# A change to a kernel

A Trainium2 kernel in Tile. Each change is traced through the code before it is run; then its result is given, and at the end why.

## The inputs

The reference program's inputs, by name, type and shape:

~~~text
x: float32 [8, 128, 64, 64]
L0_conv_off_w: float32 [27, 128, 3, 3]
L0_conv_off_b: float32 [27]
L0_conv_w: float32 [128, 128, 3, 3]
L0_conv_b: float32 [128]
L0_conv_gamma: float32 [128]
L0_conv_beta: float32 [128]
L1_conv_gate_w: float32 [4, 128]
L1_conv_gate_b: float32 [4]
L1_conv_gate_bias: float32 [4]
L1_conv_expert_w: float32 [4, 128, 128, 3, 3]
L1_conv_expert_b: float32 [4, 128]
L1_conv_shared_w: float32 [128, 128, 3, 3]
L1_conv_shared_b: float32 [128]
~~~

## The kernel

This version passes the check below. Parts that the changes do not touch are left out, as marked.

~~~python
from contextlib import ExitStack
import concourse.bass as bass
import concourse.tile as tile
from concourse import mybir
from concourse._compat import with_exitstack
from concourse.masks import make_identity
F32 = mybir.dt.float32
I32 = mybir.dt.int32
AF = mybir.ActivationFunctionType
ALU = mybir.AluOpType
AX = mybir.AxisListType
PSUM = bass.MemoryType.PSUM
DRAM = bass.MemoryType.DRAM
P = 128
H = W = 64
HW = H * W
HP = WP = H + 2
TAPS = 9
NT = HW // P
CH = 512
NCH = HW // CH
TPC = CH // P
TH = NT // 2
NQ = HP * WP // P
TQ = 4
MARGIN = WP + 1
NE = 4
TOPK = 2
GN_EPS = 1e-5
BN_EPS = 1e-5
REACH = 2
NR = 2 * REACH + 1
T = 4
Q = T + 2 * REACH
HALF = Q * Q
NCOL = 15
NROW = H // T
NB = NROW // 2
GT = 3
NGR = NCOL // GT
EVEN = (NCOL + 1) // 2
M = 3 * T
WB = W + 2
ROWPAD = REACH
NQI = H + 2 * ROWPAD
XSTEP = TAPS * T
YSTEP = TAPS * W
GROW = NR * YSTEP
BLOCK = "block"
OFF_AT = 16
XROW = (NCOL + 1) * T * XSTEP
PLANE = 3 * WB
ROW = 3 * PLANE
# ... lines 54 to 72 left out
):
    nc = tc.nc
    B = x.shape[0]
    const = ctx.enter_context(tc.tile_pool(name="const", bufs=1))
    small = ctx.enter_context(tc.tile_pool(name="small", bufs=2))
    dram = ctx.enter_context(tc.tile_pool(name="dram", bufs=1, space=DRAM))
    gsel = const.tile([P, 32, 4], F32, name="gsel")
# ... lines 80 to 89 left out
    nhalf = const.tile([P, 1], F32, name="nhalf")
    nc.gpsimd.memset(nhalf, -0.5)
    db_sb = const.tile([P, 1], F32, name="db_sb")
    gamma_sb = const.tile([P, 1], F32, name="gamma_sb")
    beta_sb = const.tile([P, 1], F32, name="beta_sb")
    ydram = [dram.tile([P, HW], F32, name=f"yd{b}") for b in range(B)]
    ymv = const.tile([P, 2], F32, name="ymv")
    def rsqrt(dst, var, eps):
        ve = small.tile([P, 1], F32, name="ve")
        nc.vector.tensor_scalar(ve, var, eps, None, ALU.add)
        nc.gpsimd.tensor_tensor(dst, ve, nhalf, ALU.pow)
    def group_affine(ps_s, stats, scale=None, shift=None):
        mv = small.tile([P, 2], F32, name="mv")
        nc.vector.bn_aggr(mv, stats)
        pm = ps_s.tile([P, 4], F32, name="pm", tag="pss")
        nc.tensor.matmul(pm[:, 0:1], lhsT=gsel, rhs=mv[:, 0:1], start=True, stop=True)
        d = small.tile([P, 1], F32, name="d")
        nc.vector.tensor_tensor(d, mv[:, 0:1], pm[:, 0:1], ALU.subtract)
        e = small.tile([P, 1], F32, name="e")
        nc.vector.scalar_tensor_tensor(e, d, d, mv[:, 1:2], ALU.mult, ALU.add)
        pv = ps_s.tile([P, 4], F32, name="pv", tag="pss")
        nc.tensor.matmul(pv[:, 0:1], lhsT=gsel, rhs=e, start=True, stop=True)
        gm = small.tile([P, 1], F32, name="gm")
        nc.vector.tensor_tensor(gm, mv[:, 0:1], d, ALU.subtract)
        if scale is None:
            scale = small.tile([P, 1], F32, name="scale")
            shift = small.tile([P, 1], F32, name="shift")
        rsqrt(scale, pv[:, 0:1], GN_EPS)
        nc.vector.scalar_tensor_tensor(shift, gm, -1.0, scale, ALU.mult, ALU.mult)
        pooled = small.tile([P, 1], F32, name="pooled")
        nc.vector.tensor_tensor(pooled, d, scale, ALU.mult)
        return scale, shift, pooled
    def clear_border(t):
        nc.gpsimd.memset(t[:, 0, :], 0.0)
        nc.gpsimd.memset(t[:, HP - 1, :], 0.0)
        nc.gpsimd.memset(t[:, 1 : HP - 1, 0:1], 0.0)
        nc.gpsimd.memset(t[:, 1 : HP - 1, WP - 1 : WP], 0.0)
    def padded(pool, name):
        t = pool.tile([P, HP, WP], F32, name=name)
        clear_border(t)
        return t
    rowwise = [dram.tile([27, H, W], F32, name=f"rowwise{b}") for b in range(B)]
    colwise = [dram.tile([3, 3, 4, W, H // 4], F32, name=f"colwise{b}") for b in range(B)]
    tables_y, tables_x = (
        [dram.tile([n], F32, name=f"tab{a}{i}") for i in range(2)]
# ... lines 135 to 137 left out
    steps = const.tile([P, NR], F32, name="steps")
    for r in range(NR):
        nc.gpsimd.memset(steps[:, r : r + 1], float(REACH - r))
    ones_r = const.tile([P, 1], F32, name="ones_r")
# ... lines 142 to 144 left out
    most = const.tile([P, B], F32, name="most")
    pads = [const.tile([P, NQI, W], F32, name=f"pad{i}") for i in range(2)]
    count_i = const.tile([1, 1], I32, name="count_i")
    def dense():
        with ExitStack() as st:
            st.enter_context(tc.manual_schedule())
            a1 = st.enter_context(tc.tile_pool(name="d1", bufs=1))
            a2 = st.enter_context(tc.tile_pool(name="d2", bufs=2))
            a3 = st.enter_context(tc.tile_pool(name="d3", bufs=2))
            a6 = st.enter_context(tc.tile_pool(name="d6", bufs=5))
            ps_c = st.enter_context(tc.tile_pool(name="ps_c", bufs=1, space=PSUM))
            ps_q = st.enter_context(tc.tile_pool(name="ps_q", bufs=3, space=PSUM))
            ps_y = st.enter_context(tc.tile_pool(name="ps_y", bufs=1, space=PSUM))
            picked = a1.tile([P, EVEN, 2, Q, Q], F32, name="picked")
# ... lines 159 to 161 left out
            offw_sb = a1.tile([P, TAPS, 32], F32, name="offw_sb")
            nc.gpsimd.memset(offw_sb[:, :, 27:32], 0.0)
            offu_sb = [a1.tile([P, 3, 32], F32, name=f"offu_sb{i}") for i in range(2)]
            offv_sb = a1.tile([P, 3, 32], F32, name="offv_sb")
# ... lines 166 to 168 left out
            offb_sb = a1.tile([P, 1], F32, name="offb_sb")
            nc.gpsimd.memset(offb_sb, 0.0)
            ident = a1.tile([P, P], F32, name="ident")
# ... lines 172 to 176 left out
            nudge = a1.tile([P, 2], F32, name="nudge")
# ... lines 178 to 186 left out
            place_i = a1.tile([P, 3], I32, name="place_i")
            place = a1.tile([P, 3], F32, name="place")
            beside = a1.tile([P, 1], F32, name="beside")
# ... lines 190 to 203 left out
            combos = [a1.tile([P, H // 2, W], F32, name=f"combo{i}") for i in range(2)]
# ... lines 205 to 210 left out
            x_wts = [a1.tile([P, XROW], F32, name=f"xwts{i}") for i in range(3)]
# ... lines 212 to 214 left out
            y_wts = [a1.tile([P, T, 3, W, 3], F32, name=f"ywts{i}") for i in range(3)]
            samples = [a1.tile([P, 31, 3, WB], F32, name=f"samples{i}") for i in range(2)]
            dw_sb = a1.tile([P, TAPS, P], F32, name="dw_sb")
            ystats = a1.tile([P, B, NB + 1, 6], F32, name="ystats")
            ymvs = a1.tile([P, B, 2], F32, name="ymvs")
            count_f = a1.tile([1, 1], F32, name="count_f")
            nc.scalar.activation(count_f, nhalf[0:1], AF.Sigmoid)
            xts, ss, late = {}, {}, []
            bands = [(b, j) for b in range(B) for j in range(NB)]
            def pause(n):
                for _ in range(n):
                    yield
            def load_quarter(b, q):
                if b >= B:
                    return
                rows = slice(16 * q, 16 * q + 16)
                nc.sync.dma_start(
                    out=pads[b % 2][:, ROWPAD + 16 * q : ROWPAD + 16 * q + 16],
                    in_=x[b].rearrange("c (h w) -> c h w", w=W)[:, rows],
                )
            def chunks(b):
                return [
                    pads[b % 2][:, ROWPAD + 8 * c : ROWPAD + 8 * c + 8].rearrange(
                        "p h w -> p (h w)"
                    )
                    for c in range(NCH)
                ]
            means = {}
            def statistics(b):
                if b >= B:
                    return
                stats = small.tile([P, NCH, 6], F32, name="stats")
                for c, part in enumerate(chunks(b)):
                    nc.vector.bn_stats(stats[:, c, :], part)
                    if c == NCH - 1:
                        means[b] = small.tile([P, 2], F32, name="mv")
                        nc.vector.bn_aggr(means[b], stats)
                    yield
            def tables(b):
# ... lines 254 to 256 left out
                part = chunks(b)
                mv = means.pop(b)
                yield BLOCK
                pm = ps_c.tile([P, CH], F32, name="pm", tag="pc")
                nc.tensor.matmul(pm[:, 0:1], lhsT=gsel, rhs=mv[:, 0:1], start=True, stop=True)
                yield from pause(2 if b < 2 else 5)
                d = small.tile([P, 1], F32, name="d")
                nc.vector.tensor_tensor(d, mv[:, 0:1], pm[:, 0:1], ALU.subtract)
                ev = small.tile([P, 1], F32, name="e")
                nc.vector.scalar_tensor_tensor(ev, d, d, mv[:, 1:2], ALU.mult, ALU.add)
                gm = small.tile([P, 1], F32, name="gm")
                nc.vector.tensor_tensor(gm, mv[:, 0:1], d, ALU.subtract)
                yield BLOCK
                pv = ps_c.tile([P, CH], F32, name="pv", tag="pc")
                nc.tensor.matmul(pv[:, 0:1], lhsT=gsel, rhs=ev, start=True, stop=True)
                yield from pause(2)
                ve = small.tile([P, 1], F32, name="ve")
# ... lines 274 to 277 left out
                scale = small.tile([P, 1], F32, name="scale")
                nc.gpsimd.tensor_tensor(scale, ve, nhalf, ALU.pow)
                yield from pause(8 if b < 2 else 4)
                shift = small.tile([P, 1], F32, name="shift")
                nc.vector.scalar_tensor_tensor(shift, gm, -1.0, scale, ALU.mult, ALU.mult)
                yield
                for c in range(NCH):
                    if c in (0, 2, 4, 6) and (b or c < 6):
                        nc.scalar.activation(
                            part[c], part[c], AF.Identity, bias=shift, scale=scale
                        )
                    else:
# ... lines 290 to 292 left out
                om = a1.tile([P, 2, HW // 4], F32, name="om", tag="om")
# ... lines 294 to 297 left out
                def combine(j):
# ... lines 299 to 302 left out
                    for half in range(2):
# ... lines 304 to 307 left out
                        n = H // 4
                        (nc.vector if b or j == 1 or half == 0 else nc.gpsimd).tensor_tensor(
                            combo_of[j][:, half * n : half * n + n], *rows, op
                        )
# ... lines 312 to 317 left out
                def tap(j, kx):
                    if kx == 1 and b:
                        pcs[j] = ps_c.tile([P, CH], F32, name="pc", tag="pc")
                    elif kx == 1:
                        pcs[j] = ps_q.tile([P, 2, CH], F32, name="pq")[:, 0]
# ... lines 323 to 333 left out
                def taken(j):
                    return pcs.pop(j).rearrange("p (t w) -> p t w", w=W)
                def block(j):
                    yield BLOCK
                    for kx in (1, 0, 2):
                        tap(j, kx)
                    yield from pause(2)
                PACE = 2, 2, 2
                quad = omr.rearrange("p (t i w) -> p i t w", i=4, w=W)
                halves = [(t[:, 0 : H // 4], t[:, H // 4 :]) for t in combos]
                def row(k):
                    return pad[:, ROWPAD - 1 + k :][:, 0 : H - 3 : 4]
                def mix(out, a, times, c):
                    if times in (1, -1):
                        op = ALU.add if times == 1 else ALU.subtract
                        nc.vector.tensor_tensor(out, c, a, op)
                    else:
                        nc.vector.scalar_tensor_tensor(out, a, float(times), c, ALU.mult, ALU.add)
# ... lines 352 to 369 left out
                def pair(n):
                    yield BLOCK
                    pc = ps_c.tile([P, CH], F32, name="pc", tag="pc")
                    for i, j in enumerate(((1, 2), (3, 4), (0, 5))[n]):
                        weight = quad_of[j]
                        for kx in (1, 0, 2):
                            lo, hi = max(0, 1 - kx), min(W, W + 1 - kx)
                            for q in range(4):
                                nc.tensor.matmul(
                                    pc[32 * q : 32 * q + 32, CH // 2 * i : CH // 2 * (i + 1)]
                                    .rearrange("p (h w) -> p h w", w=W)[:, :, lo:hi],
                                    lhsT=weight[:, kx],
# ... lines 382 to 386 left out
                                )
                    pcs[n] = pc.rearrange("p (i t w) -> p i t w", i=2, w=W)
                    yield from pause(2)
                if b < 2:
                    for j in (1, 2):
                        yield from combine(j)
                    yield from block(1)
                    nc.scalar.activation(even, taken(1), AF.Identity, bias=offb_sb)
                    yield from combine(0)
                    yield from block(2)
# ... lines 397 to 411 left out
                else:
# ... lines 413 to 415 left out
                    yield from pair(0)
                    nc.scalar.activation(quad[:, 0], pcs[0][:, 0], AF.Identity, bias=offb_sb)
                    nc.scalar.copy(quad[:, 1], pcs[0][:, 1])
                    yield from pause(4)
# ... lines 420 to 425 left out
                    yield from pair(2)
                    ends = om[:, 1, 0:CH].rearrange("p (i t w) -> p i t w", i=2, w=W)
                    nc.scalar.copy(ends, pcs[2])
                    for at, a, times, c in (
# ... lines 430 to 438 left out
                for half in (slice(0, H // 8), slice(H // 8, H // 4)):
                    yield from pause(2)
                    if b or half.start == 0:
                        nc.scalar.copy(turned[:, half], by_rows[:, half])
                    else:
                        nc.vector.tensor_copy(turned[:, half], by_rows[:, half])
                yield from pause(4)
                for j in range(4):
                    (nc.sync if b or j % 2 == 0 else nc.scalar).dma_start(
                        out=rowwise[b][:, H // 4 * j : H // 4 * (j + 1)].rearrange(
                            "s h w -> s (h w)"
# ... lines 450 to 452 left out
                for j in range(4):
                    (nc.sync if b or j % 2 else nc.gpsimd).dma_start(
                        out=colwise[b][:, :, j].rearrange("k u w h -> u k (w h)"),
                        in_=om[32 * j + 9 : 32 * j + 18, 1],
# ... lines 457 to 467 left out
                def turned_in(engine, k, outs, parts, v):
                    parts = slice(W + parts.start, W + parts.stop)
                    engine.dma_start(
                        out=raw_off[parts, v, 0].rearrange("p (a h) -> p a h", h=H // 4),
                        in_=colwise[b][k].rearrange("u q w h -> w (u q) h")[outs],
                    )
# ... lines 474 to 494 left out
                def moved(side, t, *dims):
                    one = raw_off[sides[side], 0, t, 0:1]
                    step = {"v": [6 * W, 3], "j": [1, W], "u": [W + 1, 3]}
                    return bass.AP(
                        tensor=one.tensor, offset=one.offset - 1,
                        ap=[list(one.ap[0])] + [step[d] for d in dims],
                    )
                def store_x(j0, j1, engine):
                    for w, n, slot in ((0, 2, NCOL * T), (W - 2, 2, NCOL * T + 2), (2, NCOL * T, 0)):
                        engine.dma_start(
                            out=bass.AP(
                                tensor=x_table[b].tensor,
                                offset=x_table[b].offset + j0 * XROW + slot * XSTEP,
                                ap=[[XSTEP, n], [XROW, j1 - j0], [1, XSTEP]],
                            ),
                            in_=dist[W + w : W + w + n, j0 * XSTEP : j1 * XSTEP].rearrange(
                                "p (j k) -> p j k", k=XSTEP
                            ),
                        )
# ... lines 514 to 517 left out
                def nudged(parts):
                    for i in range(2):
                        one = raw_off[parts, 2 * i, 0]
                        nc.vector.tensor_scalar(one, one, nudge[parts, i : i + 1], None, ALU.add)
                def distances_y():
                    nc.vector.tensor_copy(by_y, moved(0, 0, "v", "j", "u"))
                    nc.vector.tensor_copy(by_y[:, :, 0, 0], raw_off[sides[0], :, 0, 2 * W])
                    nc.vector.tensor_copy(by_y[:, :, W - 1, 2], raw_off[sides[0], :, 0, W - 1])
                def distances_x():
                    for out_, in_ in (
                        (by_x, moved(1, 0, "j", "u", "v")),
                        (by_x[:, 0, 0], raw_off[sides[1], :, 0, 2 * W]),
                        (by_x[:, W - 1, 2], raw_off[sides[1], :, 0, W - 1]),
                    ):
                        nc.vector.tensor_scalar(out_, in_, in_tile, None, ALU.add)
                nudged(sides[0])
                distances_y()
                work = a1.tile([P, NR, YSTEP], F32, name="work", tag="om")
                one_of = lambda i: work[0:W, i]
                def tent(i):
                    nc.scalar.activation(
                        one_of(i), dist[0:W], AF.Abs, bias=steps[0:W, i : i + 1]
                    )
                    yield
                    nc.scalar.activation(one_of(i), one_of(i), AF.Relu, bias=1.0, scale=-1.0)
                def other_tent(i):
                    at, d = REACH - i, dist[0:W]
                    nc.vector.tensor_scalar(
                        one_of(i), d, -1.0, float(1 - at), ALU.mult, ALU.add
                    )
                    nc.vector.scalar_tensor_tensor(
                        one_of(i), d, float(1 + at), one_of(i), ALU.add, ALU.min
                    )
                    nc.vector.tensor_scalar(one_of(i), one_of(i), 0.0, None, ALU.max)
# ... lines 552 to 558 left out
                def store_y(i, n, rows=slice(0, H)):
                    nc.sync.dma_start(
                        out=bass.AP(
                            tensor=y_table[b].tensor,
                            offset=y_table[b].offset + rows.start * GROW + i * T * YSTEP,
                            ap=[[GROW, rows.stop - rows.start], [T * YSTEP, n], [1, YSTEP]],
                        ),
                        in_=work[rows, i : i + n],
                    )
                def masked(i):
                    nc.vector.tensor_tensor(work[0:W, i], work[0:W, i], mask, ALU.mult)
# ... lines 570 to 620 left out
            def load_y(g, k, engine, halves=(0, 1)):
                if g >= len(bands):
                    return
                b, j = bands[g]
                first, last = max(0, k - 2 * REACH), min(T - 1, k)
                n, h = len(halves), halves[0]
                engine.dma_start(
                    out=y_wts[g % 3][
# ... lines 629 to 638 left out
            def load_x(g, engine):
                if g >= len(bands):
                    return
                b, j = bands[g]
                for h in range(2):
                    engine.dma_start(
# ... lines 645 to 651 left out
            def spread(g, tiles=(0, NCOL + 1), sides_=(0, 1), clip=True):
                if g >= len(bands):
                    return
                part = x_wts[g % 3].rearrange("p (c k) -> p c k", c=NCOL + 1)
                for side in sides_:
                    first = tiles[0] + (tiles[0] + side) % 2
                    if first < min(tiles[1], NCOL):
                        some = part[:, first : min(tiles[1], NCOL) : 2]
                        nc.scalar.activation(some, some, AF.Abs, bias=columns[side])
                    if side == 0 and tiles[1] > NCOL:
                        some = part[:, NCOL]
                        nc.scalar.activation(some, some, AF.Abs, bias=columns[side])
                if clip:
                    some = part[:, tiles[0] : tiles[1]]
                    nc.vector.tensor_scalar(some, some, -1.0, 0.0, ALU.add, ALU.min)
            def pick(g):
                if g >= len(bands):
                    return
                b, j = bands[g]
                for h in range(2):
                    one = pads[b % 2][:, 2 * T * j + T * h : 2 * T * j + T * h + 1, 0:1]
# ... lines 673 to 679 left out
            def pixels(g, turn_odd=False):
                if g >= len(bands):
                    return
                xts[g] = a2.tile([P, NCOL, P], F32, name="xt")
                if turn_odd:
                    for side in range(2):
                        nc.vector.tensor_copy(
                            picked_odd[:, :, :, T * side : T * side + T].rearrange(
                                "p c h x y -> p c h (x y)"
                            ),
                            picked[
                                :, 1 - side : EVEN - side, :, T * side : T * side + T
                            ].rearrange("p c h x y -> p c h (x y)"),
                        )
                for c0 in range(0, NCOL if turn_odd else EVEN, 4):
                    n = min(4, NCOL - c0)
                    if turn_odd:
                        pt = ps_q.tile([P, 2, CH], F32, name="pq")[:, 0].rearrange(
                            "p (c n) -> p c n", n=P
                        )
                    else:
                        pt = ps_c.tile([P, 4, P], F32, name="pt", tag="pc")
                    for c in range(c0, c0 + n):
                        one = picked[:, c] if c < EVEN else picked_odd[:, c - EVEN]
                        nc.tensor.transpose(
                            pt[:, c - c0], one.rearrange("p h x y -> p (h x y)"), ident
                        )
                    (nc.vector.tensor_copy if turn_odd else nc.scalar.copy)(
                        xts[g][:, c0 : c0 + n], pt[:, 0:n]
                    )
                    yield
            def share(g, piece, move):
                if g >= len(bands):
                    return
                side = piece % 2
                rows = slice(HALF // 2 * piece, HALF // 2 * (piece + 1))
                move(
                    out=xts[g][rows, EVEN:].rearrange("p c n -> p (c n)"),
                    in_=xts[g][rows, 1 - side : EVEN - side].rearrange("p c n -> p (c n)"),
                )
            MOVES = (
                nc.vector.tensor_copy, nc.scalar.copy, nc.vector.tensor_copy, nc.sync.dma_start
            )
            def width(q):
                return GT * T + 2 * (q in (0, NGR - 1))
            def weights(n):
                if n >= len(bands) * NGR:
                    return
                g, q = divmod(n, NGR)
                s = a6.tile([P, M, 3 * (GT * T + 2)], F32, name="s")
                by_x = x_wts[g % 3].rearrange("p (c m x) -> p m c x", m=M, x=3)
                by_y = y_wts[g % 3].rearrange("p r y w x -> p (r y) w x")
                main = GT * T * q
                parts = [(2 * (q == 0), main, 2 + main, GT * T)]
                if q == 0:
                    parts.append((0, NCOL * T, 0, 2))
                if q == NGR - 1:
                    parts.append((GT * T, NCOL * T + 2, W - 2, 2))
                for at, c, w, k in parts:
                    nc.vector.tensor_tensor(
                        s[:, :, 3 * at : 3 * (at + k)].rearrange("p m (c x) -> p m c x", x=3),
                        by_x[:, :, c : c + k], by_y[:, :, w : w + k], ALU.mult,
                    )
                ss[n] = s
            def sample(n):
                g, q = divmod(n, NGR)
                s, wide = ss.pop(n), 3 * width(q)
                pq = ps_q.tile([P, 2, CH], F32, name="pq")
                by_m = pq[:, :, 0 : M * wide].rearrange("p h (m k) -> p h m k", m=M)
                at = 0
                for c in range(GT * q, GT * q + GT):
                    k = 3 * (T + 2 * (c in (0, NCOL - 1)))
                    for h in range(2):
                        rows = slice(HALF * h, HALF * h + HALF)
                        nc.tensor.matmul(
                            by_m[:, h, :, at : at + k],
                            lhsT=xts[g][rows, c // 2 + EVEN * (c % 2)],
                            rhs=s[rows, :, at : at + k],
                            start=True, stop=True,
                        )
                    at += k
                t = samples[g % 2]
                one = t[:, 6:7, 0, 0:1]
                first = 0 if q == 0 else 2 + GT * T * q
                (nc.scalar.copy if g or q < 3 else nc.vector.tensor_copy)(
                    bass.AP(
                        tensor=one.tensor, offset=one.offset + first,
                        ap=[
                            list(one.ap[0]), [M * PLANE, 2], [PLANE, M], [WB + 1, 3],
                            [1, width(q)],
                        ],
                    ),
                    by_m.rearrange("p h m (a x) -> p h m x a", x=3),
                )
            inner = slice(1, W + 1)
            def edges(g):
                j, t = bands[g][1], samples[g % 2]
                nc.vector.tensor_copy(t[:, 6:30, 2, 1], t[:, 6:30, 0, 0])
                nc.vector.tensor_copy(t[:, 6:30, 0, W], t[:, 6:30, 2, W + 1])
                if j == 0:
                    nc.vector.tensor_copy(t[:, 5, :, inner], t[:, 6, :, inner])
                if j == NB - 1:
                    nc.vector.tensor_copy(t[:, 30, :, inner], t[:, 29, :, inner])
            def hand_on(g):
                nc.vector.tensor_copy(
                    samples[(g + 1) % 2][:, 2:6, :, inner], samples[g % 2][:, 26:30, :, inner]
                )
            def conv(g):
                b, j = bands[g]
                o = 2 * T * j - 1
                spans = (
                    [(0, 7)] if j == 0 else [(o, 8)] if j < NB - 1 else [(o, 5), (o + 5, 4)]
                )
                for e, (o, n) in enumerate(spans):
                    py = ps_y.tile([P, CH], F32, name="py")[:, 0 : n * W]
                    for i in range(TAPS):
                        yy, xx = divmod(i, 3)
                        m = 3 * (o + 1 - yy - 2 * T * j + 2) + yy
                        nc.tensor.matmul(
                            py,
                            lhsT=dw_sb[:, 3 * (2 - yy) + 2 - xx],
                            rhs=samples[g % 2][:, m : m + 3 * n - 2 : 3, xx, 1 : W + 1],
                            start=(i == 0), stop=(i == TAPS - 1),
                        )
                        yield
                    y = a3.tile([P, CH], F32, name="y")[:, 0 : n * W]
                    nc.scalar.activation(y, py, AF.Identity, bias=db_sb)
                    late.append((nc.vector.bn_stats, ystats[:, b, j + e, :], y))
                    nc.sync.dma_start(out=ydram[b][:, o * W : (o + n) * W], in_=y)
            made, later = tables(0), tables(1)
            for q in range(4):
                load_quarter(0, q)
# ... lines 812 to 825 left out
            def reach():
                near = a1.tile([P, B], F32, name="near")
                nc.vector.tensor_scalar(near, most, float(REACH), None, ALU.is_lt)
                pn = ps_c.tile([P, CH], F32, name="pn", tag="pc")[:, 0:B]
                nc.tensor.matmul(pn[0:1], lhsT=ones_r, rhs=near, start=True, stop=True)
                nc.vector.tensor_reduce(count_f, pn[0:1], AX.X, ALU.add)
                nc.vector.tensor_copy(count_i, count_f)
# ... lines 833 to 838 left out
            nc.sync.dma_start(out=dw_sb, in_=dw)
            for t, src in ((db_sb, db), (gamma_sb, gamma), (beta_sb, beta)):
                nc.sync.dma_start(out=t, in_=src)
            for q in range(4):
# ... lines 843 to 847 left out
            AHEAD = 5
            for n in range(AHEAD):
                weights(n)
            HALVES = (0, EVEN), (EVEN, NCOL + 1)
# ... lines 852 to 856 left out
            PIXELS, BLOCKS, SPREAD = (0, 1), (2, 3, 4, 7, 8), (1, 3, 5, 7)
            SHARE = 6, 4, 8, 2
            def quad_weights():
                v0, v1, v2, v3, v4, v5 = quad_of
                nc.vector.tensor_tensor(v2, v0, v5, ALU.add)
                nc.vector.tensor_tensor(v1, v2, v3, ALU.add)
                nc.vector.tensor_tensor(v2, v2, v3, ALU.subtract)
                nc.vector.scalar_tensor_tensor(v4, v5, 4.0, v0, ALU.mult, ALU.add)
                nc.vector.scalar_tensor_tensor(v3, v3, 2.0, v4, ALU.mult, ALU.add)
                nc.vector.scalar_tensor_tensor(v4, v4, 2.0, v3, ALU.mult, ALU.subtract)
                for v, n in ((v1, -6.0), (v2, -6.0), (v3, 24.0), (v4, 24.0)):
                    nc.vector.tensor_scalar(v, v, 1.0 / n, None, ALU.mult)
            def put_off():
                for f, *args in late:
                    f(*args)
                late.clear()
            def tick():
                nonlocal asked
                if not asked:
                    asked = next(made, None) == BLOCK
            for g in range(len(bands) + 1):
                b, j = bands[g] if g < len(bands) else (B, 0)
                if j == NB - 4:
                    means_of = statistics(b + 2)
                turned = pixels(g + 2)
                if j == NB - 2:
                    tick()
                for q in range(NGR):
                    if g < len(bands):
                        sample(g * NGR + q)
                        if g:
                            weights(g * NGR + q + AHEAD)
                        if g == 0 and q == 2:
                            for k in range(Q):
                                load_y(2, k, nc.gpsimd)
                    if g == 0 and q == 1:
                        for _ in range(4):
                            next(later)
                    if q == 1:
                        put_off()
                taps = conv(g - 1) if g else iter(())
                twice = 2 if g and bands[g - 1][1] == NB - 1 else 1
                for done, _ in enumerate(taps):
                    part, odd = divmod(done, twice)
                    if odd == 0 and part in PIXELS:
                        next(turned, None)
                    if odd == 0 and part == 2:
                        load_x(g + 3, nc.gpsimd)
                        if g < len(bands):
                            edges(g)
                    if odd == 0 and part > 6:
                        for k in range(T * (part - 7), T * (part - 6)):
                            load_y(g + 3, k, nc.gpsimd)
                    if odd == 0 and part in SPREAD:
                        step, half = divmod(SPREAD.index(part), 2)
                        if step:
                            spread(g + 2, HALVES[half], ())
                        else:
                            spread(g + 2, sides_=(half,), clip=False)
                    if odd == 0 and part in SHARE:
                        piece = SHARE.index(part)
                        share(g + 2, piece, MOVES[piece])
                    if odd == 0 and j == NB - 4 and 0 < part < 7:
                        next(means_of, None)
                    if odd == 0 and j == NB - 3 and part == 0:
                        for _ in range(2):
                            next(means_of, None)
                    if odd == 0 and j == NB - 3 and part == 4 and b + 2 < B:
                        for _ in made:
                            pass
                        asked, made = True, tables(b + 2)
                        next(made)
                    if odd == 0 and part in BLOCKS and asked:
                        asked = False
                        tick()
                    for _ in range(3 + (g < NB) if twice == 1 else 1 + done % 2):
                        tick()
                    if odd == 0 and part == 4:
                        pick(g + 3)
                        if 2 <= j < 5:
                            load_quarter(b + 2, j - 1)
                    if odd == 0 and part == 8 and j == 1:
                        load_quarter(b + 2, 0)
                if g == 0:
# ... lines 941 to 954 left out
                if g == 3:
                    quad_weights()
                if j < NB - 1 and g < len(bands):
                    late.append((hand_on, g))
                xts.pop(g - 1, None)
                if j == 1 and b:
                    nc.vector.bn_aggr(ymvs[:, b - 1], ystats[:, b - 1])
                if (b, j) == (B - 1, 1):
                    reach()
            put_off()
            nc.vector.bn_aggr(ymvs[:, B - 1], ystats[:, B - 1])
            mstats = a1.tile([P, 6], F32, name="mstats")
            nc.vector.bn_stats(mstats, ymvs[:, :, 0])
            vsum = a1.tile([P, 1], F32, name="vsum")
            nc.vector.tensor_reduce(vsum, ymvs[:, :, 1], AX.X, ALU.add)
# ... lines 970 to 973 left out
    def general():
        with ExitStack() as st:
            a1 = st.enter_context(tc.tile_pool(name="g1", bufs=1))
            a2 = st.enter_context(tc.tile_pool(name="g2", bufs=2))
            gp = st.enter_context(tc.tile_pool(name="gp", bufs=8))
            ap4 = st.enter_context(tc.tile_pool(name="ap4", bufs=4))
            gdram = st.enter_context(tc.tile_pool(name="gdram", bufs=1, space=DRAM))
            ps_s = st.enter_context(tc.tile_pool(name="ps_s", bufs=1, space=PSUM))
            ps_o = st.enter_context(tc.tile_pool(name="ps_o", bufs=1, space=PSUM))
            ps_x = st.enter_context(tc.tile_pool(name="ps_x", bufs=1, space=PSUM))
            ps_t = st.enter_context(tc.tile_pool(name="ps_t", bufs=2, space=PSUM))
            ps_y = st.enter_context(tc.tile_pool(name="ps_y", bufs=2, space=PSUM))
            ystats = a1.tile([P, B * NCH, 6], F32, name="ystats")
            ident = a1.tile([P, P], F32, name="ident")
            make_identity(nc, ident)
            offw_sb = a1.tile([P, TAPS, 27], F32, name="offw_sb")
# ... lines 990 to 994 left out
            base = a1.tile([P, NT, 27], F32, name="base")
            gi = a1.tile([P, NT, 3, 3], I32, name="gi", tag="fl_i")
            bb = a1.tile([P, 27], F32, name="bb")
# ... lines 998 to 1004 left out
            gj = a1.tile([P, NT, 3, 3], I32, name="gj", tag="fl_i")
# ... lines 1006 to 1015 left out
            tables = [gdram.tile([MARGIN + HP * WP, 4 * P], F32, name=f"table{i}") for i in range(2)]
            views = [t.rearrange("r (s c) -> r s c", c=P) for t in tables]
            rest = HP * WP - NQ * P
            zeros = a1.tile([MARGIN, P], F32, name="zeros")
# ... lines 1020 to 1028 left out
            dw_sb = a1.tile([P, TAPS, P], F32, name="dw_sb")
            nc.sync.dma_start(out=dw_sb, in_=dw)
            def prepare(b, made):
# ... lines 1032 to 1035 left out
                stats = small.tile([P, NCH, 6], F32, name="stats")
                for c in range(NCH):
                    nc.vector.bn_stats(stats[:, c, :], pad[:, 1 + 8 * c : 9 + 8 * c, 1 : W + 1])
                scale, shift, _ = group_affine(ps_s, stats)
                for c in range(NCH):
                    part = pad[:, 1 + 8 * c : 9 + 8 * c, 1 : W + 1]
                    nc.scalar.activation(part, part, AF.Identity, bias=shift, scale=scale)
                yield
                wts = a2.tile([P, NT, TAPS, 4], F32, name="wts")
                idx = a2.tile([P, NT, TAPS], I32, name="idx")
                for h in range(2):
                    po = ps_o.tile([P, TH, 27], F32, name="po")
                    for c in range(TH // TPC):
                        pc = ps_o.tile([27, CH], F32, name="pc")
                        r = 8 * (h * (TH // TPC) + c)
                        for k in range(TAPS):
                            ky, kx = divmod(k, 3)
                            nc.tensor.matmul(
                                pc,
                                lhsT=offw_sb[:, k, :],
                                rhs=pad[:, r + ky : r + ky + 8, kx : kx + W],
# ... lines 1057 to 1059 left out
                        oc = a2.tile([27, CH], F32, name="oc", bufs=1)
                        nc.scalar.copy(oc, pc)
                        for j in range(TPC):
                            nc.tensor.transpose(
# ... lines 1064 to 1067 left out
                    om = a1.tile([P, TH, 27], F32, name="om")
# ... lines 1069 to 1073 left out
                    fl_i = a1.tile([P, TH, 18], I32, name="fl_i")
                    nc.vector.tensor_copy(fl_i, pos)
                    fl = a1.tile([P, TH, 18], F32, name="fl")
                    nc.vector.tensor_copy(fl, fl_i)
                    up = a1.tile([P, TH, 18], F32, name="up")
# ... lines 1079 to 1083 left out
                    lin = a1.tile([P, TH, TAPS], F32, name="lin")
# ... lines 1085 to 1088 left out
                    wy = a1.tile([P, TH, 18], F32, name="wy")
# ... lines 1090 to 1102 left out
                for q in range(0, NQ, TQ):
                    n = min(TQ, NQ - q)
                    tq = a2.tile([P, TQ, P], F32, name="tq")
                    for q4 in range(0, n, 4):
                        n4 = min(4, n - q4)
                        px = ps_x.tile([P, 4, P], F32, name="px")
# ... lines 1109 to 1119 left out
            def sample(b, wts, idx, between):
                for g in range(NCH):
                    py = ps_y.tile([P, CH], F32, name="py")
                    for k in range(TAPS):
                        pt = ps_t.tile([P, TPC, P], F32, name="pt")
                        for j in range(TPC):
                            t = g * TPC + j
                            quad = gp.tile([P, 4 * P], F32, name="quad")
                            nc.gpsimd.indirect_dma_start(
                                out=quad,
                                out_offset=None,
                                in_=tables[b % 2],
                                in_offset=bass.IndirectOffsetOnAxis(ap=idx[:, t, k : k + 1], axis=0),
                            )
                            acc = ap4.tile([P, P], F32, name="acc")
                            nc.scalar.activation(
                                acc, quad[:, 0:P], AF.Copy, scale=wts[:, t, k, 0:1]
                            )
                            for s in range(1, 4):
                                nc.vector.scalar_tensor_tensor(
                                    acc, quad[:, s * P : (s + 1) * P], wts[:, t, k, s : s + 1], acc,
                                    ALU.mult, ALU.add,
                                )
                            nc.tensor.transpose(pt[:, j, :], acc, ident)
                        val = ap4.tile([P, CH], F32, name="val", bufs=2)
                        nc.scalar.copy(val, pt.rearrange("p j c -> p (j c)"))
                        nc.tensor.matmul(
                            py, lhsT=dw_sb[:, k, :], rhs=val, start=(k == 0), stop=(k == TAPS - 1)
                        )
                    y = a2.tile([P, CH], F32, name="yg")
                    nc.scalar.activation(y, py, AF.Identity, bias=db_sb)
                    nc.vector.bn_stats(ystats[:, b * NCH + g, :], y)
                    nc.sync.dma_start(out=ydram[b][:, g * CH : (g + 1) * CH], in_=y)
                    next(between, None)
                    next(between, None)
# ... lines 1155 to 1163 left out
    def layer1():
        yscale = small.tile([P, 1], F32, name="yscale", bufs=1)
        rsqrt(yscale, ymv[:, 1:2], BN_EPS)
        nc.vector.tensor_tensor(yscale, yscale, gamma_sb, ALU.mult)
        yshift = small.tile([P, 1], F32, name="yshift", bufs=1)
        nc.vector.tensor_tensor(yshift, ymv[:, 0:1], yscale, ALU.mult)
        nc.vector.tensor_tensor(yshift, beta_sb, yshift, ALU.subtract)
        with ExitStack() as st:
            st.enter_context(tc.manual_schedule())
            b1 = st.enter_context(tc.tile_pool(name="b1", bufs=1))
            b2 = st.enter_context(tc.tile_pool(name="b2", bufs=2))
            ps_s = st.enter_context(tc.tile_pool(name="ps_s", bufs=1, space=PSUM))
            ps_m = st.enter_context(tc.tile_pool(name="ps_m", bufs=7, space=PSUM))
            NG = 4
            TR = H // 2 // NG
            ident = b1.tile([P, P], F32, name="ident")
# ... lines 1180 to 1184 left out
            lower = b1.tile([P, NE, NE], F32, name="lower")
# ... lines 1186 to 1193 left out
            x1s = inside[0], b1.tile([P, HW], F32, name="x1")
            xt0 = inside[1]
            def load(b):
                if b >= B:
                    return
                x1 = x1s[b % 2]
                for q in range(4):
                    part = slice(q * HW // 4, (q + 1) * HW // 4)
                    nc.sync.dma_start(out=x1[:, part], in_=ydram[b][:, part])
                    if b == 0:
                        nc.sync.dma_start(out=xt0[:, part], in_=x[b, :, part])
                loaded[b] = x1
            load(0)
            sw_sb = b1.tile([P, TAPS, P], F32, name="sw_sb")
            ew_sb = b1.tile([P, NE, TAPS, P], F32, name="ew_sb")
            gw_sb = b1.tile([P, NE], F32, name="gw_sb")
            gb_sb = b1.tile([P, NE], F32, name="gb_sb")
            gbias_sb = b1.tile([P, NE], F32, name="gbias_sb")
            eb_sb = b1.tile([P, NE], F32, name="eb_sb")
            sb_sb = b1.tile([P, 1], F32, name="sb_sb")
# ... lines 1214 to 1224 left out
            def prepare(b, made):
                x1 = loaded.pop(b)
                stats = small.tile([P, NCH, 6], F32, name="stats")
# ... lines 1228 to 1255 left out
                mv = small.tile([P, 2], F32, name="mv")
# ... lines 1257 to 1259 left out
                pm = ps_s.tile([P, 4], F32, name="pm", tag="pss")
                nc.tensor.matmul(pm[:, 0:1], lhsT=gsel, rhs=mv[:, 0:1], start=True, stop=True)
                yield
                d = small.tile([P, 1], F32, name="d")
                nc.vector.tensor_tensor(d, mv[:, 0:1], pm[:, 0:1], ALU.subtract)
                ev = small.tile([P, 1], F32, name="e")
                nc.vector.scalar_tensor_tensor(ev, d, d, mv[:, 1:2], ALU.mult, ALU.add)
                gm = small.tile([P, 1], F32, name="gm")
                nc.vector.tensor_tensor(gm, mv[:, 0:1], d, ALU.subtract)
                yield
                pv = ps_s.tile([P, 4], F32, name="pv", tag="pss")
                nc.tensor.matmul(pv[:, 0:1], lhsT=gsel, rhs=ev, start=True, stop=True)
                yield
                scale = small.tile([P, 1], F32, name="scale")
                rsqrt(scale, pv[:, 0:1], GN_EPS)
                yield
                shift = small.tile([P, 1], F32, name="shift")
                nc.vector.scalar_tensor_tensor(shift, gm, -1.0, scale, ALU.mult, ALU.mult)
                pooled = small.tile([P, 1], F32, name="pooled")
                nc.vector.tensor_tensor(pooled, d, scale, ALU.mult)
                inv = small.tile([P, 1], F32, name="inv")
                nc.vector.reciprocal(inv, scale)
                def normalise(c):
                    nc.scalar.activation(
                        pad2[:, 1 + 8 * c : 9 + 8 * c, 1 : W + 1],
                        x1[:, c * CH : (c + 1) * CH].rearrange("p (h w) -> p h w", w=W),
                        AF.Identity, bias=shift, scale=scale,
                    )
                yield
                pg = ps_s.tile([P, NE], F32, name="pg", tag="pss")
# ... lines 1290 to 1294 left out
                score = small.tile([P, NE], F32, name="score")
# ... lines 1296 to 1299 left out
                biased = small.tile([P, NE], F32, name="biased")
# ... lines 1301 to 1303 left out
                ahead = small.tile([P, NE, NE], F32, name="ahead")
                nc.vector.tensor_tensor(ahead, others, mine, ALU.is_equal)
                nc.vector.tensor_tensor(ahead, ahead, lower, ALU.mult)
                more = small.tile([P, NE, NE], F32, name="more")
# ... lines 1308 to 1311 left out
                rank = small.tile([P, NE], F32, name="rank")
                nc.vector.tensor_reduce(rank, ahead, AX.X, ALU.add)
                wd = small.tile([P, NE], F32, name="wd")
# ... lines 1315 to 1317 left out
                tot = small.tile([P, 1], F32, name="tot", bufs=1)
# ... lines 1319 to 1321 left out
                bmix = small.tile([P, 1], F32, name="bmix")
                def mix_biases():
                    mb = small.tile([P, NE], F32, name="mb", bufs=1)
                    nc.vector.tensor_tensor(mb, eb_sb, wd, ALU.mult)
                    nc.vector.tensor_reduce(bmix, mb, AX.X, ALU.add)
                    nc.vector.scalar_tensor_tensor(bmix, bmix, sb_sb, gm, ALU.add, ALU.add)
                normalise(3)
                yield
                vs = [b1.tile([P, 4 * TR, WP], F32, name="v", bufs=6) for _ in range(NG)]
# ... lines 1331 to 1343 left out
                wmix = b2.tile([P, 3, 3, P], F32, name="wmix")
                u1 = b2.tile([P, 3, P], F32, name="u1")
                u2 = b2.tile([P, 3, P], F32, name="u2")
# ... lines 1347 to 1391 left out
            for b in range(B):
# ... lines 1393 to 1395 left out
                for g in range(NG):
                    yo = b2.tile([P, TR, 2, W], F32, name="yo")
                    part = {}
                    def collect(j, pc, g=g, b=b, yo=yo, part=part, bmix=bmix):
                        if j == 1:
                            part["t"] = b2.tile([P, TR, W], F32, name="t1")
                            nc.scalar.activation(part["t"], pc, AF.Identity, bias=bmix, scale=0.5)
                        elif j == 2:
                            for name, sign in (("s", 0.5), ("d", -0.5)):
                                part[name] = b2.tile([P, TR, W], F32, name=name + "12")
# ... lines 1406 to 1410 left out
                        else:
# ... lines 1412 to 1416 left out
                            )
                    def product(j, kx, pc):
                        rows = {
                            0: slice(0, 2 * TR, 2), 1: slice(2 * TR, 3 * TR),
                            2: slice(3 * TR, 4 * TR), 3: slice(1, 2 * TR, 2),
                        }[j]
                        nc.tensor.matmul(
                            pc, lhsT=us[j][:, kx], rhs=vs[g][:, rows, kx : kx + W],
                            start=(kx == 0), stop=(kx == 2),
                        )
                    order = (1, 2, 0, 3)
                    pcs = {}
                    if b == g == 0:
                        pcs = {j: ps_m.tile([P, TR, W], F32, name="pc") for j in order}
# ... lines 1431 to 1433 left out
                    for j in order:
                        pc = pcs.get(j)
                        if pc is None:
                            pc = ps_m.tile([P, TR, W], F32, name="pc")
# ... lines 1438 to 1457 left out
def kernel(**inputs):
# ... lines 1459 to 1486 left out
    for name, v in laid:
        v = _np.ascontiguousarray(v)
        arrays[f"in_{name}_dram"] = v
        args.append(
            nc.dram_tensor(
# ... lines 1492 to 1494 left out
    args.append(
        nc.dram_tensor(
# ... lines 1497 to 1504 left out
~~~

## The check

Each version is built for the chip and then run in the instruction-level simulator with its race detector on. The run must end, and the outputs must be finite and agree with the reference within bounds. A version can fail by a data race, a semaphore race, a deadlock, NaN or inf, wrong values, a read of memory that it has not written, or a refusal by the build. The simulator fills memory that was never written with NaN and refuses most reads of bytes that still belong to an earlier tile. Tile gives a tile its slot at its first write; tiles of one tag take their slots in the order in which the code first writes them, while other ready work may be reordered; a deadlock over slots is found when the kernel is built.

## Change 1, to the kernel above

~~~diff
--- before.py
+++ after.py
@@ -219,7 +219,7 @@
             ymvs = a1.tile([P, B, 2], F32, name="ymvs")
             count_f = a1.tile([1, 1], F32, name="count_f")
             nc.scalar.activation(count_f, nhalf[0:1], AF.Sigmoid)
-            xts, ss, late = {}, {}, []
+            xts, ss, late, waiting = {}, {}, [], []
             bands = [(b, j) for b in range(B) for j in range(NB)]
             def pause(n):
                 for _ in range(n):
@@ -791,7 +791,10 @@
                     [(0, 7)] if j == 0 else [(o, 8)] if j < NB - 1 else [(o, 5), (o + 5, 4)]
                 )
                 for e, (o, n) in enumerate(spans):
-                    py = ps_y.tile([P, CH], F32, name="py")[:, 0 : n * W]
+                    if e == 0:
+                        py = ps_y.tile([P, CH], F32, name="py")[:, 0 : n * W]
+                    else:
+                        py = ps_c.tile([P, CH], F32, name="py2", tag="pc")[:, 0 : n * W]
                     for i in range(TAPS):
                         yy, xx = divmod(i, 3)
                         m = 3 * (o + 1 - yy - 2 * T * j + 2) + yy
@@ -802,10 +805,15 @@
                             start=(i == 0), stop=(i == TAPS - 1),
                         )
                         yield
-                    y = a3.tile([P, CH], F32, name="y")[:, 0 : n * W]
-                    nc.scalar.activation(y, py, AF.Identity, bias=db_sb)
-                    late.append((nc.vector.bn_stats, ystats[:, b, j + e, :], y))
-                    nc.sync.dma_start(out=ydram[b][:, o * W : (o + n) * W], in_=y)
+                    def move(e=e, o=o, n=n, py=py):
+                        y = a3.tile([P, CH], F32, name="y")[:, 0 : n * W]
+                        nc.scalar.activation(y, py, AF.Identity, bias=db_sb)
+                        late.append((nc.vector.bn_stats, ystats[:, b, j + e, :], y))
+                        nc.sync.dma_start(out=ydram[b][:, o * W : (o + n) * W], in_=y)
+                    if e < len(spans) - 1 or g == len(bands) - 1:
+                        move()
+                    else:
+                        waiting.append(move)
             made, later = tables(0), tables(1)
             for q in range(4):
                 load_quarter(0, q)
@@ -884,6 +892,8 @@
                 for q in range(NGR):
                     if g < len(bands):
                         sample(g * NGR + q)
+                        if waiting:
+                            waiting.pop()()
                         if g:
                             weights(g * NGR + q + AHEAD)
                         if g == 0 and q == 2:
~~~

### Trace

1. The hunks in order.
 - Hunk 1 adds a Python list `waiting`, which touches no memory.
 - Hunk 2 keeps span e=0 of `conv` in `ps_y` (one buffer, one bank). It puts span e=1 in `ps_c` under tag "pc" (one buffer, one bank), as [P, 512] F32, 2048 bytes.
 - Hunk 3 wraps the allocation of `y`, the ACT copy out of PSUM, the append of `bn_stats` and the store to `ydram` in `move`. It calls `move` at once for a span that is not the last, or in the last band. Otherwise it appends `move` to `waiting`.
 - Hunk 4 calls `waiting.pop()()` after `sample(g * NGR + q)`, inside `if g < len(bands):`.

2. Constants: H=64 and T=4, so NROW=16 and NB=8. NGR = 15/3 = 5. `bands` has 8B entries; L stands for 8B. `ystats` has NB+1 = 9 records per image. Bands 0 to 6 write record j, and band 7 writes records 7 and 8 (j+e). The spans cover rows 0-6, then eight rows each from 7 to 54, then 55-59 and 60-63, which makes 64 rows in all.

3. Does the closure capture the right values? `e`, `o`, `n` and `py` are bound as defaults. `b`, `j` and `g` belong to the frame of that one `conv(g)` call and are assigned once. The outer loop's `g` is a different variable. `def move(e=e, o=o, n=n, py=py):` closes this.

4. First trips. At outer g=0, `taps` is `iter(())` and `waiting` stays empty. At g=1, `conv(0)` yields nine times. The tenth advance of the generator appends `move`, because e=0 equals len(spans)-1 and 0 is not L-1. At g=2, q=0, `sample(10)` is issued and then `move` runs: ACT reads `py`, `late` gains the `bn_stats`, and SP stores rows 0-6. At q=1, `put_off()` issues the statistics.

5. Can `conv(1)` at g=2 meet the `ps_y` slot still held? Its first matmul is issued after the q loop, so the ACT read of the previous `py` already stands earlier in the code. Tile orders the new write after that read. With one buffer in `ps_y` this makes PE wait for ACT, and ACT depends only on work that already stands earlier in the code, the nine matmuls included. No cycle arises here.

6. The order inside `late` changes. At the end of outer g, `hand_on` is appended first, and the `bn_stats` joins at q=0 of g+1. `put_off` then runs `hand_on` before `bn_stats`. One copies `samples` and the other reads `y`, so they share no bytes. The `a3` pool has two buffers of `y`, and each waiting `y` is consumed at q=1 before the next one is made.

7. Middle trip at an image boundary, outer g=8. `conv(7)` has two spans. The e=0 move is immediate. Span 1 writes `py2` from done=9, and its move waits until outer g=9, q=0. Its record 8 is computed at q=1 of g=9. The aggregate `if j == 1 and b: nc.vector.bn_aggr(ymvs[:, b - 1], ...)` comes at the end of g=9, so it is after the write. The same holds at g=17 and later boundaries.

8. Does holding "pc" from done=9 of g=8 until g=9 collide with another "pc" tile? `pixels` is advanced at parts 0 and 1, which are done 0 and 2, before `py2`. The blocks of `tables` may run at parts 2, 3, 4, 7 and 8, that is done 4, 6, 8, 14 and 16. A matmul block at done 14 or 16 would request the single slot while `py2` still needs later matmuls on the same PE queue and a still later ACT read. That would be a slot deadlock.

9. Is such a block pending at j=0? `tables(b + 2)` starts at j=5, part 4, and has five blocks (pm, pv and three pairs). From there j=5 gives 15 ordinary ticks (parts 4 to 8, three each). Then j=6 and j=7 give about 27 each, so nearly 70 ticks pass before j=0. Some of the yields between the pairs lie in lines left out, among them those of `combine_pair`. Printed pauses before pair 0 add 5+2+4, plus the normalising loop. The last block may well fall before j=0, but the printed lines do not settle it. This stays a possible fault. `tables(1)` is drained by `for _ in made: pass` at g=5 at the latest, so it cannot clash at g=8.

10. The last trips decide the drain of `waiting`. At outer g=L-1, q=0 pops the move of band L-3. `conv(L-2)` then runs, with j=6 and one span. Its test is `e < len(spans) - 1`, 0 < 0, false; `g == len(bands) - 1`, L-2 against L-1, false. So its move is appended.

11. At outer g=L, the q loop still makes five trips, but `if g < len(bands):` is L < L, false. The `if waiting:` is nested there at the same depth as `if g: weights(...)`. Nothing is popped. `put_off()` at q=1 runs only what `late` holds, which contains no entry for band L-2.

12. `conv(L-1)` then takes a new `py` in `ps_y`. The old `py` has no reader, so its slot is free after its matmuls and nothing blocks. Both spans of band L-1 call `move()` at once. `waiting` still holds the move of band L-2, and no hunk calls it after the loop. The unchanged lines cannot, since the name is new.

13. Consequences: the band is (B-1, 6), with spans `(o, 8)` and o = 47. `ystats[:, B-1, 6, :]` is never written, and neither is `ydram[B-1][:, 47*64 : 55*64]`. Does anything else fill record 6? Band 5 writes record 5, and band 7 writes records 7 and 8. The only printed writer of `ystats` in `dense` is the `bn_stats` appended by `move`.

14. The first reader follows directly: `nc.vector.bn_aggr(ymvs[:, B - 1], ystats[:, B - 1])` takes all nine records of the last image, 54 words per partition, of which six were never written. `ymvs` then feeds `mstats`, and thereby the batch normalisation of every output. Later `load(B-1)` in `layer1` also reads the unwritten columns of `ydram`.

15. Operand legality of the new tile: PE writes fp32 to one bank and ACT reads PSUM into SBUF, both of which the Trainium skill's PSUM page allows. The group runs `start=(i == 0)` to `stop=(i == TAPS - 1)` in its own bank, so no other group's bits are cleared while it accumulates.

16. Weighing. The certain fault on every schedule is the dropped move of band L-2, whose statistics record is read unwritten by the final aggregate; NaN would follow from that same read. The possible fault is a slot deadlock over "pc" at an image boundary, which rests on lines left out. The forecast is a failure by the read of never-written memory, with NaN as its nearest rival description.

Verdict before the run: it reads memory that it has not written, or goes out of bounds (chance of passing: 3 in 100).

### Result

The version read memory that it had not written, or went out of bounds.

~~~text
RuntimeError: Attempt to read data for sbuf tensor ystats_192 (id: 40) accessed memory that's partially uninitialized
~~~

## Trying a fix

Step 11 found this fault: the nested `if waiting:` strands band (B-1, 6). The partially uninitialized `ystats_192` is its record 6, reaching the aggregate of step 14. A repair can pop on trip g = len(bands) too, before `put_off()`; dedenting the test keeps every deferral.

~~~diff
--- before.py
+++ after.py
@@ -893,6 +893,7 @@
                     if g < len(bands):
                         sample(g * NGR + q)
-                        if waiting:
-                            waiting.pop()()
+                    if waiting:
+                        waiting.pop()()
+                    if g < len(bands):
                         if g:
                             weights(g * NGR + q + AHEAD)
~~~

On the trip g = len(bands), q=0 now pops the last move and `put_off()` at q=1 writes record 6, before `conv(L-1)`. Its store fills the missing `ydram` columns as well. Earlier trips keep their order. The two `y` buffers suffice. The failing run got past the build, so the slot deadlock of step 8 is unlikely; a wrong value hidden behind the read remains a small risk. Chance of passing: 93 in 100.

The patched version passed the check.

The run confirms that popping on the trip g = len(bands) supplies the missing record and that the outputs agree, though the patched version was not run on a chip. The patch cures the fault: the band's statistics and rows are now written. It gives up no deferral of the change.

## Why change 1 failed

The rule is the checker's: here, every byte of `ystats` that `bn_aggr` reads must be written before that read. The missing writer follows from the code. Before the change, every span copied, queued its statistics in `late` and stored inline, and the `put_off()` after the loop emptied `late`. The change gives `waiting` no such drain. A chip would be harmed too: the statistics would include stale bytes, and eight rows of the last image would never be stored.

The trace in hindsight. Steps 10, 11 and 13 decided it, and step 14 named the likely reader.

Step 9 is false for the first boundary: "15 ordinary ticks (parts 4 to 8, three each)" and "about 27 each". The code has `3 + (g < NB)`, so outer g = 5, 6 and 7 give 20, 36 and 36, or 92, against 69 at later boundaries. Its five blocks and its drain of `tables(1)` rest partly on left-out lines.

The "pc" deadlock of steps 8 and 9 did not occur: the failing version built and ran as far as a read, and the patched version, which still holds `py2` into the next band, passed. Step 9 also names `combine_pair`, which no printed line shows.

To carry over. When work is deferred to the next trip of a software-pipelined loop, run the final trip by hand and check that the last item queued is still drained, either there or after the loop, before its result is read.
